# A change to a kernel

A Trainium2 kernel in raw Bass. Each change is traced through the code before it is run; then its result is given, and at the end why.

## The inputs

From the reference program:

~~~python
kernel_name = 'mk_metaformer_d1_conv_nhwc512_r4_04e763'
~~~

The reference program's inputs, by name, type and shape:

~~~text
x: float32 [4, 32, 49, 128]
L0_conv_Wq: float32 [128, 128]
L0_conv_Wk: float32 [128, 128]
L0_conv_Wv: float32 [128, 128]
L0_conv_Wp: float32 [128, 128]
L0_conv_bp: float32 [128]
L0_conv_wq: float32 []
L0_conv_wk: float32 []
L0_conv_wv: float32 []
L0_conv_wa: float32 []
L0_conv_wp: float32 []
L0_ffn_Wg: float32 [128, 8]
L0_ffn_W1: float32 [8, 128, 512]
L0_ffn_b1: float32 [8, 512]
L0_ffn_W2: float32 [8, 512, 128]
L0_ffn_b2: float32 [8, 128]
~~~

## The kernel

This version passes the check below. Parts that the changes do not touch are left out, as marked.

~~~python
from contextlib import ExitStack
import concourse.bass as bass
from concourse import mybir
ALU = mybir.AluOpType
ACT = mybir.ActivationFunctionType
AX = mybir.AxisListType
F32 = mybir.dt.float32
BF16 = mybir.dt.bfloat16
F16 = mybir.dt.float16
class Steps:
    def __init__(self, engine, semaphore):
        self.engine, self.semaphore, self.base, self.count = engine, semaphore, 0, 0
    def mark(self, instruction):
        instruction.then_inc(self.semaphore, 1)
        self.count += 1
        return self.count
    def wait(self, mark):
        self.engine.wait_ge(self.semaphore, self.base + mark)
def metaformer_block(nc, x, Wq, Wk, Wv, Wp, bp, lif_w, Wg, W1, b1, W2, b2, out):
    T, B, N, C = x.shape
    TB = T * B
    E, _, HID = W1.shape
# ... lines 23 to 38 stand in the diff
            return ctx.enter_context(nc.sbuf_tensor(name, shape, dt))
# ... lines 40 to 92 stand in the diff
        ffn_in = sem("ffn_in")
        consts = sem("consts")
        dve = sem("dve_step")
        actst = sem("act_step")
        pools = sem("pool_step")
        lw_exp = sem("lw_exp")
        sg_ready = sem("sg_ready")
        w_turned = sem("w_turned")
        w_ready = sem("w_ready")
        wp_split = sem("wp_split")
        var_ready = sem("var_ready")
        std_ready = sem("std_ready")
# ... lines 105 to 126 stand in the diff
        logits_done = sem("logits_done")
        gate_in = sem("gate_in")
        gate_exp = sem("gate_exp")
        score_ready = sem("score_ready")
        up_done = sem("up_done")
        gelu_done = sem("gelu_done")
        down_done = sem("down_done")
        y_added = sem("y_added")
# ... lines 135 to 141 stand in the diff
                sp.dma_start(X[:, R * g:R * g + R, :], x_v[:, R * g:R * g + R, :]).then_inc(x_in[g], 16)
            sp.dma_start(W1_s[:], W1.rearrange("e c h -> c e h")).then_inc(ffn_in, 16)
            sp.dma_start(W2_s[:], W2.rearrange("e (b h) c -> h e b c", h=128)).then_inc(ffn_in, 16)
            sp.dma_start(b1r[:], b1.rearrange("e (b h) -> (e b) h", h=128)).then_inc(ffn_in, 16)
            sp.dma_start(b2b[:], b2.rearrange("e c -> (e c)").partition_broadcast(128)
                         .rearrange("p (e c) -> p e c", c=C)).then_inc(ffn_in, 16)
            for g in range(G):
                sp.wait_ge(x_in[g], 16)
                sp.sem_inc(x_ready, 1)
            for g in range(G):
                sp.wait_ge(out_ready, g + 1)
                sp.dma_start(out_v[:, R * g:R * g + R, :], X[:, R * g:R * g + R, :]).then_inc(stored, 16)
            sp.wait_ge(stored, 16 * G)
        @block.gpsimd
# ... lines 156 to 171 stand in the diff
            m = steps.mark(m1)
            steps.wait(m)
            pool.affine_select(out=mask[:], in_=mask[:], compare_op=ALU.is_ge, fill=0.0, base=D - 1,
# ... lines 175 to 194 stand in the diff
                for i, w in enumerate((Wq, Wk, Wv, Wp)):
                    act.dma_start(wrow[:, i, :], w).then_inc(w_in, 16)
                act.dma_start(lw[:], lif_w.partition_broadcast(128)).then_inc(w_in, 16)
                act.dma_start(bp_c[:], bp.rearrange("(c a) -> c a", a=1)).then_inc(w_in, 16)
                act.dma_start(Wg_s[:], Wg).then_inc(w_in, 16)
            act.wait_ge(w_in, 16 * 7)
            nc.scalar.activation(sg[:], lw[:], ACT.Exp, scale=-1.0).then_inc(lw_exp, 1)
# ... lines 202 to 266 stand in the diff
            for g in range(G):
                for c0, c1 in CUTS:
                    for e in range(E):
                        for hb in range(HB):
# ... lines 271 to 277 stand in the diff
        @block.vector
        def _(v):
            steps = Steps(v, dve)
            do = steps.mark
            do(v.memset(lneps1[:], LN1_EPS))
            do(v.memset(lneps2[:], LN2_EPS))
            def chain(ins):
                steps.wait(do(ins))
            v.wait_ge(lw_exp, 1)
            chain(v.tensor_scalar(osg[:], sg[:], 1.0, None, ALU.add))
            chain(v.reciprocal(sg[:], osg[:]))
# ... lines 289 to 388 stand in the diff
            ex = gt[:, 1]
            chain(v.tensor_reduce(g1[:, 1, :], ex, AX.X, ALU.add))
            def first_largest(src, m, hit):
                chain(v.tensor_reduce(m, src, AX.X, ALU.max))
                chain(v.tensor_tensor(gt[:, 2], src, bc(m), ALU.is_equal))
                chain(v.tensor_tensor(gt[:, 2], gt[:, 2], rk, ALU.mult))
                chain(v.tensor_reduce(g1[:, 5, :], gt[:, 2], AX.X, ALU.max))
                chain(v.tensor_tensor(hit, gt[:, 2], bc(g1[:, 5, :]), ALU.is_equal))
            first_largest(ex, g1[:, 2, :], gt[:, 3])
            chain(v.scalar_tensor_tensor(gt[:, 4], gt[:, 3], -2.0, ex, ALU.mult, ALU.add))
            first_largest(gt[:, 4], g1[:, 3, :], gt[:, 5])
            chain(v.tensor_tensor(g1[:, 2, :], g1[:, 2, :], g1[:, 3, :], ALU.add))
            chain(v.scalar_tensor_tensor(g1[:, 2, :], g1[:, 1, :], GATE_EPS, g1[:, 2, :], ALU.mult, ALU.add))
            chain(v.reciprocal(g1[:, 4, :], g1[:, 2, :]))
            chain(v.tensor_tensor(gt[:, 3], gt[:, 3], gt[:, 5], ALU.add))
            chain(v.tensor_tensor(gt[:, 4], gt[:, 3], ex, ALU.mult))
            chain(v.tensor_tensor(score[:], gt[:, 4], bc(g1[:, 4, :]), ALU.mult))
            v.wait_ge(ffn_in, 16 * 4)
            v.wait_ge(w_turned, 2)
            v.tensor_copy(b1c[:], PS[:, 1, 0:E * HB]).then_inc(score_ready, 1)
            v.wait_ge(xn_ready, 2 * G)
            k = 0
            for g in range(G):
# ... lines 412 to 425 stand in the diff
                        steps.wait(m)
                        v.sem_inc(y_added, 1)
                        k += 1
                v.sem_inc(out_ready, 1)
        @block.tensor
        def _(pe):
            pe.wait_ge(consts, NCONST)
            pe.wait_ge(w_in, 16 * 7)
            for i in range(4):
# ... lines 435 to 557 stand in the diff
                                      start=(hb == 0), stop=(hb == HB - 1))
                m.then_inc(down_done, 1)
            pe.wait_ge(score_ready, 1)
            items = [(g, c0, c1, e) for g in range(G) for c0, c1 in CUTS for e in range(E)]
            for k, it in enumerate(items):
                up(k, *it)
                if k:
                    down(k - 1, *items[k - 1])
            down(len(items) - 1, *items[-1])
_INS = ["x", "L0_conv_Wq", "L0_conv_Wk", "L0_conv_Wv", "L0_conv_Wp", "L0_conv_bp", "lif_w", "L0_ffn_Wg",
        "L0_ffn_W1", "L0_ffn_b1", "L0_ffn_W2", "L0_ffn_b2"]
def kernel(**inputs):
    import numpy as np
    import concourse.bacc as bacc
    from concourse import mybir as mb
    from concourse.bass_utils import run_bass_kernel_spmd
    lifs = [np.reshape(inputs[f"L0_conv_{n}"], (1,)) for n in ("wq", "wk", "wv", "wa", "wp")]
    inputs = {**inputs, "lif_w": np.concatenate(lifs)}
    nc = bacc.Bacc("TRN2", target_bir_lowering=False, num_devices=1)
    arrays, args = {}, []
    for name in _INS:
        a = np.ascontiguousarray(inputs[name])
        arrays[f"in_{name}"] = a
        args.append(nc.dram_tensor(f"in_{name}", a.shape, mb.dt.from_np(a.dtype), kind="ExternalInput").ap())
    out = nc.dram_tensor("out", inputs["x"].shape, mb.dt.float32, kind="ExternalOutput").ap()
# ... lines 583 to 585 left out
~~~

## The check

Each version is built for the chip and then run in the instruction-level simulator with its race detector on. The run must end, and the outputs must be finite and agree with the reference within bounds. A version can fail by a data race, a semaphore race, a deadlock, NaN or inf, wrong values, a read of memory that it has not written, or a refusal by the build. The simulator fills memory that was never written with NaN and refuses most reads of bytes that still belong to an earlier tile. The race detector takes semaphore waits and drains, with what follows from them, as order. Queue order serves between TensorE's matmuls and transposes, except in the row-tile case below; on another engine it does not order a compute instruction's write after an earlier compute instruction's read, whatever the distance. It also counts as data races, when nothing orders them, two engines on one PSUM bank and 32-partition quadrant, reads included; two matmuls from different row tiles of one tiling mode into one bank and quadrant; and two Pool instructions in which different Q7 cores both read or both write the same 16 partitions, the cores being counted from each operand's start partition. A wait on an engine's compute instruction covers its earlier compute instructions. Most reads of SBUF or PSUM bytes last written under another tensor's name are refused, padding included.

## Change 1, to the kernel above

~~~diff
--- before.py
+++ after.py
@@ -23,16 +23,54 @@
     HB = HID // 128
     HEADS = 8
     D = C // HEADS
-    R = 7
-    G = N // R
     NPAD = 64
     PAIRS = TB // 2
     LN1_EPS, LN2_EPS, GATE_EPS = 1e-6, 1e-5, 1e-6
-    assert C == 128 and TB == 128 and HID % 128 == 0 and N % R == 0 and N <= NPAD
+    TOK = TB * N
+    TILES = TOK // 128
+    R = 7
+    G = TILES // R
+    SB = 8
+    BLOCKS = TB // SB
+    BC = SB * N
+    LAG = 7
+    SLOTS = BLOCKS + LAG
+    assert C == 128 and TB == 128 and HID % 128 == 0 and TOK % (128 * R) == 0 and N <= NPAD and BC <= 512
     W = R * 128
-    CUTS = [(0, 512), (512, W)]
-    x_v = x.rearrange("t b n c -> (t b) n c")
-    out_v = out.rearrange("t b n c -> (t b) n c")
+    CUTS = [(0, 4), (4, R)]
+    BT = BLOCKS // T
+    x_v = x.rearrange("t b n c -> (t b n) c").rearrange("(k p) c -> p k c", p=128)
+    out_v = out.rearrange("t b n c -> (t b n) c").rearrange("(k p) c -> p k c", p=128)
+    def norm1_block(g):
+        return W * g // BC
+    def norm2_block(g):
+        return (W * (g + 1) - 1) // BC
+    norm1_slot = {g: norm1_block(g) - 3 for g in range(G)}
+    norm2_slot = {g: norm2_block(g) + LAG + 1 for g in range(G)}
+    END = max(norm2_slot.values()) + 2
+    def ring_items(slot):
+        got = []
+        for g in range(G):
+            if max(norm1_block(g) - 1, -1) == slot:
+                got += [("turn", 0, g, c) for c in range(2)]
+        if slot + 1 < BLOCKS:
+            got += [("qkv", w, slot + 1, 0) for w in range(3)]
+        if 0 <= slot + 1 - LAG < BLOCKS:
+            got.append(("qkv", 3, slot + 1 - LAG, 0))
+        for g in range(G):
+            if norm2_slot[g] + 1 == slot:
+                got += [("turn", 1, g, c) for c in range(2)]
+        return got
+    def norms(slot):
+        return ([(0, g) for g in range(G) if max(norm1_slot[g], -1) == slot]
+                + [(1, g) for g in range(G) if norm2_slot[g] == slot])
+    norm_order = [x for s in range(-1, END) for x in norms(s)]
+    norm_rank = {x: i for i, x in enumerate(norm_order)}
+    item_rank, ring = {}, {}
+    for s in range(-1, END):
+        ring[s] = ring_items(s)
+        for it in ring[s]:
+            item_rank[it] = len(item_rank)
     ctx = ExitStack()
     with ctx:
         def sb(name, shape, dt=F32):
@@ -40,53 +78,54 @@
         def sem(name):
             return ctx.enter_context(nc.semaphore(name))
         PS = ctx.enter_context(nc.psum_tensor("PS", [128, 8, 512], F32))
-        def banks(b, n, cols):
-            return PS[:, b:b + n, :].rearrange("p b c -> p (b c)")[:, 0:cols]
-        X = sb("X", [128, N, C])
+        RING, KVT_BANK, KV_BANK, Y_BANK, PERM_BANK = 0, 2, 3, 5, 7
+        X = sb("X", [128, TILES, C])
         XD = sb("XD", [128, R, C])
         XN = sb("XN", [128, R, C])
-        xT = sb("xT", [128, N, TB])
-        spikes = sb("spikes", [128, 3, TB, NPAD], BF16)
-        H = [sb(f"H{i}", [128, 3, W]) for i in range(2)]
-        V = sb("V", [128, 3 * R, B])
-        KT = [sb(f"KT{i}", [128, 4, 128], BF16) for i in range(2)]
-        VT = [sb(f"VT{i}", [128, 4, 128], BF16) for i in range(2)]
+        xT = sb("xT", [128, TOK])
+        spikes = [sb(f"spikes{i}", [128, 3, SB, NPAD], BF16) for i in range(2)]
+        H = [sb(f"H{i}", [128, SB, 4, N]) for i in range(3)]
+        U = sb("U", [128, 4, N])
+        VV = sb("VV", [128, 4, N])
+        OM = sb("OM", [128, 4, N])
+        KVT = [sb(f"KVT{i}", [128, 2, 4, 128], BF16) for i in range(2)]
         KV = [sb(f"KV{i}", [128, 4, 2, 128], BF16) for i in range(2)]
         Y = sb("Y", [128, C, PAIRS], F16)
-        ysp = [sb(f"ysp{i}", [128, W], BF16) for i in range(2)]
-        osp = [sb(f"osp{i}", [128, W], BF16) for i in range(2)]
+        HY = sb("HY", [128, N, B])
+        VY = sb("VY", [128, N, B])
+        ysp = [sb(f"ysp{i}", [128, B, N], BF16) for i in range(2)]
+        osp = sb("osp", [128, TOK], BF16)
         shift = sb("shift", [128, 2, 304], F16)
         mask = sb("mask", [128, HEADS, D])
         identf = sb("identf", [128, 128])
         identb = sb("identb", [128, 128], BF16)
-        ones = H[1][:, 0, 0:608].rearrange("p (a b) -> p a b", a=2)
-        wrow = H[1][:, 1, 0:512].rearrange("p (a b) -> p a b", a=4)
+        ones = HY[:].rearrange("p n b -> p (n b)")[:, 0:608].rearrange("p (a b) -> p a b", a=2)
+        wrow = HY[:].rearrange("p n b -> p (n b)")[:, 608:1120].rearrange("p (a b) -> p a b", a=4)
         wT = sb("wT", [128, 4, C])
         wpT = sb("wpT", [128, 3, C], BF16)
-        wres = sb("wres", [128, 2, C])
+        wres = VY[:].rearrange("p n b -> p (n b)")[:, 0:2 * C].rearrange("p (a b) -> p a b", a=2)
         bp_c = sb("bp_c", [128, 1])
         bsg = sb("bsg", [128, 1])
         lw = sb("lw", [128, 5])
         sg = sb("sg", [128, 5])
         osg = sb("osg", [128, 5])
-        stats = sb("stats", [128, N, 6])
-        ln = sb("ln", [128, 6, N])
-        mean, rstd = ln[:, 0, :], ln[:, 5, :]
+        stats = sb("stats", [128, TILES, 6])
+        ln = sb("ln", [128, 2, 6, TILES])
         Wg_s = sb("Wg_s", [128, E])
         W1_s = sb("W1_s", [128, E, HID])
         W2_s = sb("W2_s", [128, E, HB, C])
         b1r = sb("b1r", [E * HB, 128])
         b1c = sb("b1c", [128, E * HB])
         b2b = sb("b2b", [128, E, C])
-        g1 = sb("g1", [128, 6, N])
+        g1 = sb("g1", [128, 6, TILES])
         rank = sb("rank", [128, E])
-        score = sb("score", [128, N, E])
+        score = sb("score", [128, TILES, E])
         lneps1 = sb("lneps1", [128, 1])
         lneps2 = sb("lneps2", [128, 1])
-        free = spikes[:].rearrange("p w t n -> p (w t n)").bitcast(F32)
+        free = Y[:].rearrange("p c n -> p (c n)").bitcast(F32)
         hid = [free[:, i * HB * 512:(i + 1) * HB * 512].rearrange("p (b c) -> p b c", b=HB) for i in range(2)]
-        gt = free[:, 4096:4096 + 6 * N * E].rearrange("p (k n e) -> p k n e", k=6, e=E)
-        XD2 = free[:, 8192:9216].rearrange("p (k a c) -> p k a c", k=2, c=C)
+        gt = osp[:].bitcast(F32)[:, 0:6 * TILES * E].rearrange("p (k n e) -> p k n e", k=6, e=E)
+        XD2 = H[0][:].rearrange("p s w n -> p (s w n)")[:, 0:1024].rearrange("p (k a c) -> p k a c", k=2, c=C)
         x_in = [sem(f"x_in{g}") for g in range(G)]
         x_ready = sem("x_ready")
         w_in = sem("w_in")
@@ -105,22 +144,19 @@
         rstd_ready = sem("rstd_ready")
         xn_ready = sem("xn_ready")
         xt_turned = sem("xt_turned")
-        xt_copied = sem("xt_copied")
-        qkv_done = sem("qkv_done")
-        qkv_copied = sem("qkv_copied")
-        h_used = sem("h_used")
+        ring_done = sem("ring_done")
+        ring_copied = sem("ring_copied")
+        block_done = sem("block_done")
         kvt_turned = sem("kvt_turned")
-        kt_copied = sem("kt_copied")
-        vt_copied = sem("vt_copied")
+        kvt_copied = sem("kvt_copied")
         kv_done = sem("kv_done")
         kv_masked = sem("kv_masked")
         y_done = sem("y_done")
         y_copied = sem("y_copied")
         perm_done = sem("perm_done")
         perm_copied = sem("perm_copied")
+        hy_used = sem("hy_used")
         ysp_ready = sem("ysp_ready")
-        wp_done = sem("wp_done")
-        wp_copied = sem("wp_copied")
         osp_ready = sem("osp_ready")
         osp_turned = sem("osp_turned")
         res_added = sem("res_added")
@@ -135,7 +171,7 @@
         out_ready = sem("out_ready")
         stored = sem("stored")
         block = ctx.enter_context(nc.Block())
-        NW_DMAS = 10
+        PERM = [(n, min(n + 14, N)) for n in range(0, N, 14)]
         @block.sync
         def _(sp):
             for g in range(G):
@@ -156,16 +192,22 @@
         def _(pool):
             steps = Steps(pool, pools)
             steps.mark(pool.memset(ones, 1.0))
-            steps.mark(pool.memset(spikes[:, :, :, N:NPAD], 0.0))
+            steps.mark(pool.memset(spikes[0][:, :, :, N:NPAD], 0.0))
+            steps.mark(pool.memset(spikes[1][:, :, :, N:NPAD], 0.0))
             pool.memset(Y[:], 0.0).then_inc(consts, 1)
-            steps.wait(2)
+            steps.wait(3)
             one = ones[:, 0, 0:128]
             pool.affine_select(out=identf[:], in_=one, compare_op=ALU.is_equal, fill=0.0, base=0,
                                pattern=[[-1, 128]], channel_multiplier=1).then_inc(consts, 1)
             pool.affine_select(out=identb[:], in_=one, compare_op=ALU.is_equal, fill=0.0, base=0,
                                pattern=[[-1, 128]], channel_multiplier=1).then_inc(consts, 1)
             pool.affine_select(out=shift[:], in_=ones, compare_op=ALU.is_equal, fill=0.0, base=127,
-                               pattern=[[-64, 2], [-1, 304]], channel_multiplier=1).then_inc(consts, 1)
+                               pattern=[[-64, 2], [-1, 304]], channel_multiplier=1).then_inc(pools, 1)
+            steps.count += 1
+            steps.wait(steps.count)
+            pool.memset(shift[64:128, 0, :], 0.0).then_inc(consts, 1)
+            pool.memset(shift[0:64, 1, :], 0.0).then_inc(consts, 1)
+            pool.wait_ge(consts, 5)
             m1 = pool.affine_select(out=mask[:], in_=ones[:, 0, 0:128].rearrange("p (h d) -> p h d", d=D),
                                     compare_op=ALU.is_ge, fill=0.0, base=0,
                                     pattern=[[-D, HEADS], [0, D]], channel_multiplier=1)
@@ -175,20 +217,18 @@
                                pattern=[[D, HEADS], [0, D]], channel_multiplier=-1).then_inc(consts, 1)
             pool.iota(rank[:], pattern=[[-1, E]], base=E, channel_multiplier=0,
                       allow_small_or_imprecise_dtypes=True).then_inc(consts, 1)
-            for phase in range(2):
-                pool.wait_ge(rstd_ready, phase + 1)
-                for g in range(G):
-                    rows = X[:, R * g:R * g + R, :]
-                    bc = lambda c: c[:, R * g:R * g + R].unsqueeze(2).to_broadcast([128, R, C])
-                    k = phase * G + g
-                    if k:
-                        pool.wait_ge(xn_ready, k)
-                    m = steps.mark(pool.tensor_tensor(XD[:], rows, bc(mean), ALU.subtract))
-                    steps.wait(m)
-                    if k:
-                        pool.wait_ge(xt_turned, k)
-                    pool.tensor_tensor(XN[:], XD[:], bc(rstd), ALU.mult).then_inc(xn_ready, 1)
-        NCONST = 6
+            for k, (phase, g) in enumerate(norm_order):
+                rows = X[:, R * g:R * g + R, :]
+                bc = lambda row: ln[:, phase, row, R * g:R * g + R].unsqueeze(2).to_broadcast([128, R, C])
+                pool.wait_ge(rstd_ready, k + 1)
+                if k:
+                    pool.wait_ge(xn_ready, k)
+                m = steps.mark(pool.tensor_tensor(XD[:], rows, bc(0), ALU.subtract))
+                steps.wait(m)
+                if k:
+                    pool.wait_ge(xt_turned, k)
+                pool.tensor_tensor(XN[:], XD[:], bc(5), ALU.mult).then_inc(xn_ready, 1)
+        NCONST = 7
         @block.scalar
         def _(act):
             with nc.allow_non_contiguous_dma(reason="a column of biases"):
@@ -202,65 +242,65 @@
             act.wait_ge(w_turned, 1)
             nc.scalar.activation(wT[:].rearrange("p a c -> p (a c)"), PS[:, 0, :], ACT.Copy).then_inc(w_ready, 1)
             act.wait_ge(sg_ready, 1)
-            def spread(phase, eps):
-                act.wait_ge(var_ready, phase + 1)
-                nc.scalar.activation(ln[:, 4, :], ln[:, 3, :], ACT.Sqrt, bias=eps, scale=1.0 / C).then_inc(std_ready, 1)
-            def copy_turned(g, k):
-                act.wait_ge(xt_turned, k + 1)
-                nc.scalar.activation(xT[:, R * g:R * g + R, :].rearrange("p n t -> p (n t)"),
-                                     banks(6, 2, W), ACT.Copy).then_inc(xt_copied, 1)
-            spread(0, lneps1[:])
-            copy_turned(0, 0)
-            for g in range(G):
-                if g + 1 < G:
-                    copy_turned(g + 1, g + 1)
-                if g >= 2:
-                    act.wait_ge(h_used, g - 1)
-                for w in range(3):
-                    act.wait_ge(qkv_done, 3 * g + w + 1)
-                    nc.scalar.activation(H[g % 2][:, w, :], banks(2 * w, 2, W), ACT.Copy,
-                                         scale=sg[:, w:w + 1]).then_inc(qkv_copied, 1)
-            NI = PAIRS // 4
-            def y_copy(i):
-                act.wait_ge(y_done, i + 1)
-                for par in range(2):
-                    rows = slice(64 * par, 64 * par + N)
-                    src = PS[rows, 4:6, :].rearrange("p b (i h c) -> p (b i) h c", i=2, h=2)[:, :, par, :]
-                    nc.scalar.activation(Y[rows, :, 4 * i:4 * i + 4].rearrange("p c i -> p i c"), src,
-                                         ACT.Copy).then_inc(y_copied, 1)
-            for i in range(NI):
-                act.wait_ge(kvt_turned, 2 * i + 2)
+            def spread(phase, g):
+                act.wait_ge(var_ready, norm_rank[phase, g] + 1)
+                cols = slice(R * g, R * g + R)
+                nc.scalar.activation(ln[:, phase, 4, cols], ln[:, phase, 3, cols], ACT.Sqrt,
+                                     bias=(lneps1, lneps2)[phase][:], scale=1.0 / C).then_inc(std_ready, 1)
+            def copy_item(item):
+                kind, w, b, c = item
+                n = item_rank[item]
+                act.wait_ge(ring_done, n + 1)
+                bank = PS[:, RING + n % 2, :]
+                if kind == "turn":
+                    k0, k1 = (R * b + x for x in CUTS[c])
+                    nc.scalar.activation(xT[:, 128 * k0:128 * k1], bank[:, 0:128 * (k1 - k0)],
+                                         ACT.Copy).then_inc(ring_copied, 1)
+                    return
+                slot = b + (LAG if w == 3 else 0)
+                if slot >= 3:
+                    act.wait_ge(block_done, slot - 2)
+                dst = H[slot % 3][:, :, w, :]
+                src = bank[:, 0:BC].rearrange("p (s n) -> p s n", n=N)
+                if w == 3:
+                    nc.scalar.activation(dst, src, ACT.Identity, scale=sg[:, 4:5],
+                                         bias=bsg[:, 0:1]).then_inc(ring_copied, 1)
+                else:
+                    nc.scalar.activation(dst, src, ACT.Copy, scale=sg[:, w:w + 1]).then_inc(ring_copied, 1)
+            def copy_kvt(i):
+                act.wait_ge(kvt_turned, i + 1)
                 if i >= 2:
                     act.wait_ge(kv_done, i - 1)
-                nc.scalar.activation(VT[i % 2][:].rearrange("p a c -> p (a c)"), PS[:, 1, :],
-                                     ACT.Copy).then_inc(vt_copied, 1)
-                if i:
-                    y_copy(i - 1)
-            y_copy(NI - 1)
-            def copy_perm(g):
-                act.wait_ge(perm_done, g + 1)
-                if g >= 2:
-                    act.wait_ge(ysp_ready, g - 1)
-                for par in range(2):
-                    dst = H[g % 2][:, 0, :].rearrange("p (r a) -> p r a", a=2)[:, :, par]
-                    nc.scalar.activation(dst, PS[:, par, 0:W // 2], ACT.Copy,
-                                         scale=sg[:, 3:4]).then_inc(perm_copied, 1)
-            def copy_wp(g):
-                act.wait_ge(wp_done, g + 1)
-                if g >= 2:
-                    act.wait_ge(osp_ready, g - 1)
-                nc.scalar.activation(H[g % 2][:, 1, :], banks(2, 2, W), ACT.Identity, scale=sg[:, 4:5],
-                                     bias=bsg[:, 0:1]).then_inc(wp_copied, 1)
-            act.wait_ge(h_used, G)
-            for g in range(G + 1):
-                if g < G:
-                    copy_perm(g)
-                if g:
-                    copy_wp(g - 1)
-            spread(1, lneps2[:])
-            act.wait_ge(qkv_done, 3 * G)
-            for g in range(G):
-                copy_turned(g, G + g)
+                nc.scalar.activation(KVT[i % 2][:].rearrange("p w a c -> p (w a c)"), PS[:, KVT_BANK, :].bitcast(BF16),
+                                     ACT.Copy).then_inc(kvt_copied, 1)
+            def copy_y(i):
+                for half in range(2):
+                    act.wait_ge(y_done, 2 * i + half + 1)
+                    for par in range(2):
+                        rows = slice(64 * par, 64 * par + N)
+                        src = PS[rows, Y_BANK + half, :].rearrange("p (i h c) -> p i h c", i=2, h=2)[:, :, par, :]
+                        p0 = 4 * i + 2 * half
+                        nc.scalar.activation(Y[rows, :, p0:p0 + 2].rearrange("p c i -> p i c"), src,
+                                             ACT.Copy, scale=D ** -0.5).then_inc(y_copied, 1)
+            def copy_perm(t):
+                if t:
+                    act.wait_ge(hy_used, t)
+                for c, (n0, n1) in enumerate(PERM):
+                    act.wait_ge(perm_done, len(PERM) * t + c + 1)
+                    k = n1 - n0
+                    src = PS[:, PERM_BANK, 0:k * B].rearrange("p (n h j) -> p n h j", n=k, h=2)
+                    dst = HY[:, n0:n1, :].rearrange("p n (j h) -> p n h j", h=2)
+                    nc.scalar.activation(dst, src, ACT.Copy, scale=sg[:, 3:4]).then_inc(perm_copied, 1)
+            for slot in range(-1, END):
+                for x_ in norms(slot):
+                    spread(*x_)
+                for it in ring[slot]:
+                    copy_item(it)
+                if 1 <= slot <= BLOCKS:
+                    copy_kvt(slot - 1)
+                    copy_y(slot - 1)
+                    if slot % BT == 0:
+                        copy_perm(slot // BT - 1)
             act.wait_ge(gate_in, 1)
             nc.scalar.activation(gt[:, 1], gt[:, 0], ACT.Exp).then_inc(gate_exp, 1)
             k = 0
@@ -271,7 +311,8 @@
                             act.wait_ge(up_done, k + 1)
                             if k >= 2 * HB:
                                 act.wait_ge(down_done, k // HB - 1)
-                            nc.scalar.activation(hid[(k // HB) % 2][:, hb, 0:c1 - c0], PS[:, hb, 0:c1 - c0],
+                            cols = slice(0, 128 * (c1 - c0))
+                            nc.scalar.activation(hid[(k // HB) % 2][:, hb, cols], PS[:, hb, cols],
                                                  ACT.Gelu, bias=b1c[:, e * HB + hb:e * HB + hb + 1]
                                                  ).then_inc(gelu_done, 1)
                             k += 1
@@ -289,100 +330,115 @@
             chain(v.tensor_scalar(osg[:], sg[:], -1.0, 1.0, ALU.mult, ALU.add))
             v.wait_ge(w_in, 16 * 7)
             v.tensor_tensor(bsg[:], bp_c[:], sg[:, 4:5], ALU.mult).then_inc(sg_ready, 1)
-            def ln_math(phase):
-                s = stats[:].rearrange("p n s -> p s n")
-                a = do(v.tensor_tensor(ln[:, 1, :], s[:, 1, :], s[:, 4, :], ALU.subtract))
-                b = do(v.tensor_tensor(ln[:, 0, :], s[:, 1, :], s[:, 4, :], ALU.add))
-                c = do(v.tensor_tensor(ln[:, 2, :], s[:, 2, :], s[:, 5, :], ALU.add))
+            def norm_stats(phase, g):
+                for k in range(R * g, R * g + R):
+                    last = do(v.bn_stats(stats[:, k, :], X[:, k, :]))
+                steps.wait(last)
+                s = stats[:, R * g:R * g + R, :].rearrange("p n s -> p s n")
+                l = ln[:, phase, :, R * g:R * g + R]
+                a = do(v.tensor_tensor(l[:, 1, :], s[:, 1, :], s[:, 4, :], ALU.subtract))
+                b = do(v.tensor_tensor(l[:, 0, :], s[:, 1, :], s[:, 4, :], ALU.add))
+                c = do(v.tensor_tensor(l[:, 2, :], s[:, 2, :], s[:, 5, :], ALU.add))
                 steps.wait(a)
-                d = do(v.tensor_tensor(ln[:, 1, :], ln[:, 1, :], ln[:, 1, :], ALU.mult))
-                steps.wait(d)
-                v.scalar_tensor_tensor(ln[:, 3, :], ln[:, 1, :], C / 4.0, ln[:, 2, :], ALU.mult,
+                d = do(v.tensor_tensor(l[:, 1, :], l[:, 1, :], l[:, 1, :], ALU.mult))
+                chain(v.tensor_scalar(l[:, 0, :], l[:, 0, :], 0.5, None, ALU.mult))
+                v.scalar_tensor_tensor(l[:, 3, :], l[:, 1, :], C / 4.0, l[:, 2, :], ALU.mult,
                                        ALU.add).then_inc(var_ready, 1)
-                steps.wait(b)
-                chain(v.tensor_scalar(ln[:, 0, :], ln[:, 0, :], 0.5, None, ALU.mult))
-                v.wait_ge(std_ready, phase + 1)
-                v.reciprocal(ln[:, 5, :], ln[:, 4, :]).then_inc(rstd_ready, 1)
-            for g in range(G):
-                v.wait_ge(x_ready, g + 1)
-                for r in range(R):
-                    last = do(v.bn_stats(stats[:, R * g + r, :], X[:, R * g + r, :]))
-            steps.wait(last)
-            ln_math(0)
+            def norm_spread(phase, g):
+                l = ln[:, phase, :, R * g:R * g + R]
+                v.wait_ge(std_ready, norm_rank[phase, g] + 1)
+                v.reciprocal(l[:, 5, :], l[:, 4, :]).then_inc(rstd_ready, 1)
+            def add_residual(g):
+                v.wait_ge(osp_turned, g + 1)
+                rows = X[:, R * g:R * g + R, :].rearrange("p n c -> p (n c)")
+                v.wait_ge(xn_ready, norm_rank[0, g] + 1)
+                v.tensor_tensor(rows, PS[:, PERM_BANK, :].bitcast(BF16)[:, 0:W], rows,
+                                ALU.add).then_inc(res_added, 1)
+                v.wait_ge(res_added, g + 1)
             v.wait_ge(w_ready, 1)
             WpT = wT[:, 3, :]
             chain(v.tensor_copy(wpT[:, 0, :], WpT))
             chain(v.tensor_tensor(wres[:, 0, :], WpT, wpT[:, 0, :], ALU.subtract))
             chain(v.tensor_copy(wpT[:, 1, :], wres[:, 0, :]))
             chain(v.tensor_tensor(wres[:, 1, :], wres[:, 0, :], wpT[:, 1, :], ALU.subtract))
-            v.tensor_copy(wpT[:, 2, :], wres[:, 1, :]).then_inc(wp_split, 1)
-            def lif(h, rows, parts, out_ap, in_ap, done):
-                hv = h.rearrange("p (r t b) -> p r t b", t=T, b=B)
-                vv = V[:, 0:rows, :]
-                left = None
-                for t in range(T):
-                    if t:
-                        steps.wait(left)
-                        for n, (r0, r1, w) in enumerate(parts):
-                            last = do(v.scalar_tensor_tensor(hv[:, r0:r1, t, :], vv[:, r0:r1, :], osg[:, w:w + 1],
-                                                             hv[:, r0:r1, t, :], ALU.mult, ALU.add))
-                        steps.wait(last)
-                    if t < T - 1:
-                        left = do(v.scalar_tensor_tensor(vv, hv[:, :, t, :], 1.0, hv[:, :, t, :], ALU.is_lt,
-                                                         ALU.mult))
-                return v.tensor_scalar(out_ap, in_ap, 1.0, None, ALU.is_ge).then_inc(done, 1)
-            v.wait_ge(consts, NCONST)
-            for g in range(G):
-                v.wait_ge(qkv_copied, 3 * g + 3)
-                lif(H[g % 2][:].rearrange("p w c -> p (w c)"), 3 * R, [(w * R, w * R + R, w) for w in range(3)],
-                    spikes[:, :, :, R * g:R * g + R].rearrange("p w t n -> p w n t"),
-                    H[g % 2][:].rearrange("p w (n t) -> p w n t", t=TB), h_used)
-            NI = PAIRS // 4
+            m = do(v.tensor_copy(wpT[:, 2, :], wres[:, 1, :]))
+            steps.wait(m)
+            do(v.memset(OM[:], 1.0))
+            do(v.memset(U[:], 0.0))
+            steps.wait(steps.count)
+            for w, col in enumerate((0, 1, 2, 4)):
+                do(v.tensor_scalar(OM[:, w, :], OM[:, w, :], osg[:, col:col + 1], None, ALU.mult))
+            v.memset(VY[:], 0.0).then_inc(wp_split, 1)
+            steps.wait(steps.count)
             def mask_kv(i):
                 v.wait_ge(kv_done, i + 1)
                 if i >= 2:
-                    v.wait_ge(y_done, i - 1)
-                src = PS[:, 2:4, :].rearrange("p h (i c) -> p h i c", i=4)
+                    v.wait_ge(y_done, 2 * i - 2)
+                src = PS[:, KV_BANK:KV_BANK + 2, :].rearrange("p h (i c) -> p h i c", i=4)
                 dst = KV[i % 2][:].rearrange("p i h c -> p h i c")
                 mb = mask[:].rearrange("p h d -> p (h d)").unsqueeze(1).to_broadcast([128, 8, 128])
                 mb = mb.rearrange("p (h i) c -> p h i c", h=2)
                 v.tensor_tensor(dst, src, mb, ALU.mult).then_inc(kv_masked, 1)
-            for i in range(NI):
-                v.wait_ge(kvt_turned, 2 * i + 1)
-                if i >= 2:
-                    v.wait_ge(kv_done, i - 1)
-                v.tensor_copy(KT[i % 2][:].rearrange("p a c -> p (a c)"), PS[:, 0, :]).then_inc(kt_copied, 1)
-                if i:
-                    mask_kv(i - 1)
-            mask_kv(NI - 1)
-            for g in range(G + 2):
-                if g < G:
-                    v.wait_ge(perm_copied, 2 * g + 2)
-                    if g >= 2:
-                        v.wait_ge(wp_done, g - 1)
-                    lif(H[g % 2][:, 0, :], R, [(0, R, 3)], ysp[g % 2][:], H[g % 2][:, 0, :], ysp_ready)
-                if 1 <= g <= G:
-                    v.wait_ge(wp_copied, g)
-                    if g >= 3:
-                        v.wait_ge(osp_turned, g - 2)
-                    lif(H[(g - 1) % 2][:, 1, :], R, [(0, R, 4)], osp[(g - 1) % 2][:], H[(g - 1) % 2][:, 1, :],
-                        osp_ready)
-                if g >= 2:
-                    k = g - 2
-                    v.wait_ge(osp_turned, k + 1)
-                    rows = X[:, R * k:R * k + R, :].rearrange("p n c -> p (n c)")
-                    m = v.tensor_tensor(rows, PS[:, 4, :].bitcast(BF16)[:, 0:W], rows, ALU.add)
-                    m.then_inc(res_added, 1)
-                    v.wait_ge(res_added, k + 1)
-                    for r in range(R):
-                        last = do(v.bn_stats(stats[:, R * k + r, :], X[:, R * k + r, :]))
-            steps.wait(last)
-            v.wait_ge(xn_ready, G)
-            ln_math(1)
-            bc = lambda a: a.unsqueeze(2).to_broadcast([128, N, E])
+            def y_lif(t):
+                v.wait_ge(perm_copied, len(PERM) * (t + 1))
+                if t >= 2:
+                    v.wait_ge(ring_done, item_rank["qkv", 3, BT * (t - 1) - 1, 0] + 1)
+                flat = lambda a: a[:].rearrange("p n b -> p (n b)")
+                chain(v.scalar_tensor_tensor(flat(HY), flat(VY), osg[:, 3:4], flat(HY), ALU.mult, ALU.add))
+                v.tensor_scalar(ysp[t % 2][:].rearrange("p b n -> p n b"), HY[:], 1.0, None,
+                                ALU.is_ge).then_inc(ysp_ready, 1)
+                v.scalar_tensor_tensor(flat(VY), flat(HY), 1.0, flat(HY), ALU.is_lt, ALU.mult).then_inc(hy_used, 1)
+                v.wait_ge(hy_used, t + 1)
+            v.wait_ge(consts, NCONST)
+            for slot in range(-1, END):
+                if 0 <= slot < SLOTS:
+                    lo = 0 if slot < BLOCKS else 3
+                    hi = 4 if slot >= LAG else 3
+                    h, cur = H[slot % 3], slice(lo, hi)
+                    last = ("qkv", 3, slot - LAG, 0) if slot >= LAG else ("qkv", 2, slot, 0)
+                    v.wait_ge(ring_copied, item_rank[last] + 1)
+                    for st in range(SB):
+                        flat = lambda a: a.rearrange("p w n -> p (w n)")
+                        m = do(v.tensor_tensor(flat(h[:, st, cur, :]), flat(U[:, cur, :]), flat(h[:, st, cur, :]),
+                                               ALU.add))
+                        if st == 3 and 1 <= slot <= BLOCKS:
+                            mask_kv(slot - 1)
+                        steps.wait(m)
+                        m = do(v.scalar_tensor_tensor(flat(VV[:, cur, :]), flat(h[:, st, cur, :]), 1.0,
+                                                      flat(h[:, st, cur, :]), ALU.is_lt, ALU.mult))
+                        steps.wait(m)
+                        m = do(v.tensor_tensor(flat(U[:, cur, :]), flat(VV[:, cur, :]), flat(OM[:, cur, :]), ALU.mult))
+                        if st == 5:
+                            if slot % BT == 1 and 0 < slot // BT <= T:
+                                y_lif(slot // BT - 1)
+                        steps.wait(m)
+                    if slot < BLOCKS:
+                        if slot >= 2:
+                            v.wait_ge(y_done, 2 * (slot - 1))
+                        out_s = spikes[slot % 2][:, :, :, 0:N]
+                        m = v.tensor_scalar(out_s, h[:, :, 0:3, :].rearrange("p s w n -> p w s n"), 1.0, None,
+                                            ALU.is_ge)
+                        m.then_inc(block_done, 1)
+                    if slot >= LAG:
+                        ob = slot - LAG
+                        m = v.tensor_scalar(osp[:, BC * ob:BC * ob + BC].rearrange("p (s n) -> p s n", n=N),
+                                            h[:, :, 3, :], 1.0, None, ALU.is_ge)
+                        m.then_inc(osp_ready, 1)
+                        if slot >= BLOCKS:
+                            v.wait_ge(osp_ready, ob + 1)
+                            v.sem_inc(block_done, 1)
+                for phase, g in norms(slot):
+                    if phase == 0:
+                        v.wait_ge(x_ready, g + 1)
+                    else:
+                        add_residual(g)
+                    norm_stats(phase, g)
+                for x_ in norms(slot):
+                    norm_spread(*x_)
+            bc = lambda a: a.unsqueeze(2).to_broadcast([128, TILES, E])
             v.wait_ge(logits_done, 1)
-            lg = PS[:, 0, 0:N * E].rearrange("p (n e) -> p n e", e=E)
-            rk = rank[:].unsqueeze(1).to_broadcast([128, N, E])
+            lg = PS[:, 0, 0:TILES * E].rearrange("p (n e) -> p n e", e=E)
+            rk = rank[:].unsqueeze(1).to_broadcast([128, TILES, E])
             chain(v.tensor_reduce(g1[:, 0, :], lg, AX.X, ALU.max))
             v.tensor_tensor(gt[:, 0], lg, bc(g1[:, 0, :]), ALU.subtract).then_inc(gate_in, 1)
             v.wait_ge(gate_exp, 1)
@@ -412,14 +468,14 @@
                 for c0, c1 in CUTS:
                     for e in range(E):
                         v.wait_ge(down_done, k + 1)
-                        for c in range((c1 - c0) // 128):
-                            n = R * g + c0 // 128 + c
+                        for c in range(c1 - c0):
+                            n = R * g + c0 + c
                             sc = score[:, n, e:e + 1]
                             m = do(v.scalar_tensor_tensor(XD2[:, k % 2, c, :], b2b[:, e, :], sc, X[:, n, :],
                                                           ALU.mult, ALU.add))
                         steps.wait(m)
-                        for c in range((c1 - c0) // 128):
-                            n = R * g + c0 // 128 + c
+                        for c in range(c1 - c0):
+                            n = R * g + c0 + c
                             sc = score[:, n, e:e + 1]
                             m = do(v.scalar_tensor_tensor(X[:, n, :], PS[:, 4 + k % 2, c * 128:c * 128 + 128], sc,
                                                           XD2[:, k % 2, c, :], ALU.mult, ALU.add))
@@ -435,123 +491,129 @@
                 m = pe.transpose(PS[:, 0, i * 128:i * 128 + 128], wrow[:, i, :], identf[:])
             m.then_inc(w_turned, 1)
             pe.wait_ge(w_ready, 1)
-            def turn(k):
-                pe.wait_ge(xn_ready, k + 1)
-                if k:
-                    pe.wait_ge(xt_copied, k)
-                for r in range(R):
-                    m = pe.transpose(banks(6, 2, W)[:, r * 128:r * 128 + 128], XN[:, r, :], identf[:])
-                m.then_inc(xt_turned, 1)
-            turn(0)
-            for g in range(G):
-                if g + 1 < G:
-                    turn(g + 1)
-                pe.wait_ge(xt_copied, g + 1)
-                for w in range(3):
-                    if g:
-                        pe.wait_ge(qkv_copied, 3 * (g - 1) + w + 1)
-                    src = xT[:, R * g:R * g + R, :].rearrange("p n t -> p (n t)")
-                    for c0, c1 in CUTS:
-                        m = pe.matmul(banks(2 * w, 2, W)[:, c0:c1], wT[:, w, :], src[:, c0:c1], start=True,
-                                      stop=True)
-                    m.then_inc(qkv_done, 1)
-            NI = PAIRS // 4
+            def ring_item(item):
+                kind, w, b, c = item
+                n = item_rank[item]
+                bank = PS[:, RING + n % 2, :]
+                if n >= 2:
+                    pe.wait_ge(ring_copied, n - 1)
+                if kind == "turn":
+                    k0, k1 = CUTS[c]
+                    pe.wait_ge(xn_ready, norm_rank[w, b] + 1)
+                    for r in range(k0, k1):
+                        m = pe.transpose(bank[:, (r - k0) * 128:(r - k0) * 128 + 128], XN[:, r, :], identf[:])
+                    m.then_inc(ring_done, 1)
+                    if c:
+                        pe.wait_ge(ring_done, n + 1)
+                        pe.sem_inc(xt_turned, 1)
+                elif w < 3:
+                    g = (BC * (b + 1) - 1) // W
+                    pe.wait_ge(ring_copied, item_rank["turn", 0, g, 1] + 1)
+                    pe.matmul(bank[:, 0:BC], wT[:, w, :], xT[:, BC * b:BC * b + BC], start=True,
+                              stop=True).then_inc(ring_done, 1)
+                else:
+                    t = b // BT
+                    pe.wait_ge(ysp_ready, t + 1)
+                    src = ysp[t % 2][:, SB * (b % BT):SB * (b % BT) + SB, :].rearrange("p b n -> p (b n)")
+                    for part in range(3):
+                        m = pe.matmul(bank[:, 0:BC], wpT[:, part, :], src, start=(part == 0), stop=(part == 2))
+                    m.then_inc(ring_done, 1)
             def pair(w, p):
-                return spikes[:, w, 2 * p:2 * p + 2, :].rearrange("p h n -> p (h n)")
+                p *= 2
+                return spikes[p // SB % 2][:, w, p % SB:p % SB + 2, :].rearrange("p h n -> p (h n)")
             def turn_kv(i):
-                for bank, w, copied in ((0, 1, kt_copied), (1, 2, vt_copied)):
-                    if i:
-                        pe.wait_ge(copied, i)
+                pe.wait_ge(block_done, i + 1)
+                if i:
+                    pe.wait_ge(kvt_copied, i)
+                bank = PS[:, KVT_BANK, :].bitcast(BF16)
+                for w in range(2):
                     for a in range(4):
-                        m = pe.matmul(PS[:, bank, a * 128:a * 128 + 128], pair(w, 4 * i + a), identb[:],
-                                      start=True, stop=True)
-                    m.then_inc(kvt_turned, 1)
+                        k = (w * 4 + a) * 128
+                        m = pe.transpose(bank[:, k:k + 128], pair(1 + w, 4 * i + a), identb[:])
+                m.then_inc(kvt_turned, 1)
             def key_value(i):
-                pe.wait_ge(kt_copied, i + 1)
-                pe.wait_ge(vt_copied, i + 1)
+                pe.wait_ge(kvt_copied, i + 1)
                 if i:
                     pe.wait_ge(kv_masked, i)
                 for a in range(4):
                     for par in range(2):
                         rows = slice(64 * par, 64 * par + N)
-                        m = pe.matmul(PS[:, 2 + par, a * 128:a * 128 + 128], KT[i % 2][rows, a, :],
-                                      VT[i % 2][rows, a, :], start=True, stop=True)
+                        m = pe.matmul(PS[:, KV_BANK + par, a * 128:a * 128 + 128], KVT[i % 2][rows, 0, a, :],
+                                      KVT[i % 2][rows, 1, a, :], start=True, stop=True)
                 m.then_inc(kv_done, 1)
             def query(i):
                 pe.wait_ge(kv_masked, i + 1)
-                if i:
-                    pe.wait_ge(y_copied, 2 * i)
-                for a in range(4):
-                    m = pe.matmul(PS[:, 4 + a // 2, (a % 2) * 256:(a % 2) * 256 + 256], pair(0, 4 * i + a),
-                                  KV[i % 2][:, a, :, :].rearrange("p h c -> p (h c)"), start=True, stop=True)
-                m.then_inc(y_done, 1)
-            pe.wait_ge(h_used, G)
-            turn_kv(0)
-            for i in range(NI):
-                if i + 1 < NI:
-                    turn_kv(i + 1)
-                key_value(i)
-                if i:
-                    query(i - 1)
-            query(NI - 1)
-            def permute(g):
-                if g:
-                    pe.wait_ge(perm_copied, 2 * g)
-                for par in range(2):
-                    for r in range(R):
-                        n = R * g + r
+                for half in range(2):
+                    if i:
+                        pe.wait_ge(y_copied, 4 * (i - 1) + 2 * half + 2)
+                    for a in range(2):
+                        m = pe.matmul(PS[:, Y_BANK + half, a * 256:a * 256 + 256], pair(0, 4 * i + 2 * half + a),
+                                      KV[i % 2][:, 2 * half + a, :, :].rearrange("p h c -> p (h c)"), start=True,
+                                      stop=True)
+                    m.then_inc(y_done, 1)
+            perm_bank_users = [0, 0]
+            def permute(t):
+                pe.wait_ge(y_copied, 4 * BT * (t + 1))
+                if perm_bank_users[1]:
+                    pe.wait_ge(res_added, perm_bank_users[1])
+                for n0, n1 in PERM:
+                    if perm_bank_users[0]:
+                        pe.wait_ge(perm_copied, perm_bank_users[0])
+                    perm_bank_users[0] += 1
+                    for n in range(n0, n1):
                         chans = range(128 * n // N, (128 * n + 127) // N + 1)
-                        for ch in chans:
-                            s = N * ch - 128 * n
-                            m = pe.matmul(PS[:, par, r * PAIRS:(r + 1) * PAIRS], shift[:, par, 127 - s:255 - s],
-                                          Y[:, ch, :], start=(ch == chans[0]), stop=(ch == chans[-1]))
-                m.then_inc(perm_done, 1)
-            def project(g):
-                pe.wait_ge(ysp_ready, g + 1)
-                if g:
-                    pe.wait_ge(wp_copied, g)
-                for c0, c1 in CUTS:
-                    for part in range(3):
-                        m = pe.matmul(banks(2, 2, W)[:, c0:c1], wpT[:, part, :], ysp[g % 2][:, c0:c1],
-                                      start=(part == 0), stop=(part == 2))
-                m.then_inc(wp_done, 1)
+                        for par in range(2):
+                            col = ((n - n0) * 2 + par) * (B // 2)
+                            for ch in chans:
+                                s = N * ch - 128 * n
+                                m = pe.matmul(PS[:, PERM_BANK, col:col + B // 2],
+                                              shift[:, par, 127 - s:255 - s],
+                                              Y[:, ch, t * B // 2:(t + 1) * B // 2], start=(ch == chans[0]),
+                                              stop=(ch == chans[-1]))
+                    m.then_inc(perm_done, 1)
             def turn_out(g):
-                pe.wait_ge(osp_ready, g + 1)
-                if g:
-                    pe.wait_ge(res_added, g)
+                pe.wait_ge(osp_ready, norm2_block(g) + 1)
+                if perm_bank_users[0]:
+                    pe.wait_ge(perm_copied, perm_bank_users[0])
+                if perm_bank_users[1]:
+                    pe.wait_ge(res_added, perm_bank_users[1])
+                perm_bank_users[1] += 1
                 for r in range(R):
-                    m = pe.transpose(PS[:, 4, :].bitcast(BF16)[:, r * 128:r * 128 + 128],
-                                     osp[g % 2][:, r * 128:r * 128 + 128], identb[:])
+                    k = R * g + r
+                    m = pe.transpose(PS[:, PERM_BANK, :].bitcast(BF16)[:, r * 128:r * 128 + 128],
+                                     osp[:, k * 128:k * 128 + 128], identb[:])
                 m.then_inc(osp_turned, 1)
-            pe.wait_ge(y_copied, 2 * NI)
             pe.wait_ge(wp_split, 1)
-            for g in range(G + 2):
-                if g < G:
-                    permute(g)
-                if 1 <= g <= G:
-                    project(g - 1)
-                if g >= 2:
-                    turn_out(g - 2)
+            for slot in range(-1, END):
+                for phase, g in norms(slot):
+                    if phase:
+                        turn_out(g)
+                for it in ring[slot]:
+                    ring_item(it)
+                if 1 <= slot <= BLOCKS:
+                    turn_kv(slot - 1)
+                    key_value(slot - 1)
+                    query(slot - 1)
+                    if slot % BT == 0:
+                        permute(slot // BT - 1)
             pe.wait_ge(ffn_in, 16 * 4)
+            pe.wait_ge(ring_copied, len(item_rank))
             pe.transpose(PS[:, 1, 0:E * HB], b1r[:], identf[0:E * HB, 0:E * HB]).then_inc(w_turned, 1)
-            for g in range(G):
-                turn(G + g)
-            pe.wait_ge(xt_copied, 2 * G)
-            for n in range(N):
-                m = pe.matmul(PS[:, 0, n * E:n * E + E], xT[:, n, :], Wg_s[:], start=True, stop=True)
+            for n in range(TILES):
+                m = pe.matmul(PS[:, 0, n * E:n * E + E], xT[:, n * 128:n * 128 + 128], Wg_s[:], start=True, stop=True)
             m.then_inc(logits_done, 1)
             def up(k, g, c0, c1, e):
-                src = xT[:, R * g:R * g + R, :].rearrange("p n t -> p (n t)")[:, c0:c1]
+                src = xT[:, 128 * (R * g + c0):128 * (R * g + c1)]
                 for hb in range(HB):
                     if k:
                         pe.wait_ge(gelu_done, HB * (k - 1) + hb + 1)
-                    pe.matmul(PS[:, hb, 0:c1 - c0], W1_s[:, e, hb * 128:hb * 128 + 128], src, start=True,
+                    pe.matmul(PS[:, hb, 0:128 * (c1 - c0)], W1_s[:, e, hb * 128:hb * 128 + 128], src, start=True,
                               stop=True).then_inc(up_done, 1)
             def down(k, g, c0, c1, e):
                 pe.wait_ge(gelu_done, HB * (k + 1))
                 if k >= 2:
                     pe.wait_ge(y_added, k - 1)
-                for c in range((c1 - c0) // 128):
+                for c in range(c1 - c0):
                     for hb in range(HB):
                         m = pe.matmul(PS[:, 4 + k % 2, c * 128:c * 128 + 128],
                                       hid[k % 2][:, hb, c * 128:c * 128 + 128], W2_s[:, e, hb, :],
~~~

### Trace

1. The diff, hunk by hunk.
   - Constants: token tiles (`TILES`), blocks of `SB = 8` time-batch rows, `LAG`, and the schedule functions `ring_items`, `norms`, `norm_rank` and `item_rank`.
   - Buffers: `XD`/`XN` stay single. `spikes`, `KVT`, `KV` and `ysp` are doubled, `H` is tripled, and `U`, `VV`, `OM`, `HY`, `VY` are new. `ones`, `wrow` and `wres` become views of `HY`/`VY`; `hid` of `Y`, `gt` of `osp`, `XD2` of `H[0]`.
   - PSUM: a ring in banks 0 and 1, then `KVT_BANK` 2, KV 3 and 4, Y 5 and 6, `PERM_BANK` 7.
   - Semaphores: `ring_done`, `ring_copied`, `block_done`, `kvt_copied` and `hy_used` replace several others.
   - Pool: two more memsets of `shift`, `NCONST = 7`, norms in `norm_order`.
   - Scalar: a slot loop of `spread`, `copy_item`, `copy_kvt`, `copy_y`, `copy_perm`.
   - Vector: `norm_stats` per group, then a slot loop with `mask_kv` at `st == 3`, `y_lif` at `st == 5`, and norms at the end.
   - Tensor: a slot loop of `turn_out`, ring items, `turn_kv`, `key_value`, `query`, `permute`.
   - FFN: `CUTS` now count tiles, and the slices are adapted.

2. Sizes. `shift` is 304 wide and is read at `127 - s:255 - s`. The lowest s is -(N-1), so the top index is 254 + N, and 304 covers it up to about N = 49 or 50. With N a multiple of 7, N = 49 fits. Then TOK = 6272, TILES = 49, G = 7, BLOCKS = 16, BC = 392, W = 896. `BC <= 512` holds. T does not enter the norm schedule.

3. Schedule. `norm1_block` for g = 0..6 is 0, 2, 4, 6, 9, 11, 13. `norm1_slot` is -3, -1, 1, 3, 6, 8, 10, with the first raised to -1. `norm2_block` is 2, 4, 6, 9, 11, 13, 15, so `norm2_slot` is 10, 12, 14, 17, 19, 21, 23 and END = 25. Phase 0 turns stand in slots -1, 1, 3, 5, 8, 10, 12. Phase 1 turns stand in slots 11, 13, 15, 18, 20, 22, 24.

4. Ring ranks. Slot -1: turn g0 is 0 and 1, qkv block 0 is 2, 3, 4. Slot 0: qkv block 1 is 5, 6, 7. Slot 1: turn g1 is 8 and 9, qkv block 2 is 10, 11, 12. Item n uses bank n % 2 and waits `ring_copied >= n - 1`, so item n-2 has left the bank. The reuse of banks is guarded.

5. Pool constants. Increments of `consts` are `Y`, `identf`, `identb`, two `shift` memsets, `mask` and `rank`, which makes 7 and equals `NCONST`. The half memsets start at partitions 64 and 0, so cores count afresh. `steps.wait(steps.count)` stands before them and `pool.wait_ge(consts, 5)` after, which isolates them from 128-partition neighbours.

6. `norm_stats` order. b writes `l[:, 0, :]`, and the in-place `tensor_scalar(l[:, 0, :] ...)` reads it. Before that read stands only `steps.wait(a)`, and b is the mark after a; the old `steps.wait(b)` is gone. Is this an unordered read? Instructions c and d stand between. The Trainium skill's Vector engine page says a directly following read is stale, and that a semaphore wait or one intervening Vector instruction removes this. The check's wording denies queue order at any distance only for a write after a read. This is a possible race, left open.

7. Slot -1. The vector engine runs norms (0,0) and (0,1): `var_ready` reaches 2, Scalar's two spreads pass, `rstd_ready` reaches 2. Pool writes `XN` for rank 0, Tensor issues items 0 and 1, and `xt_turned` becomes 1. Pool then writes rank 1. Items 2 to 4 follow the copies. Nothing blocks.

8. Slot 0. No norm falls here. Scalar copies items 5 to 7. The vector engine waits for `ring_copied` 5 (item 4) and finishes block 0, so `block_done` = 1. `mask_kv` is not called at slot 0. Nothing blocks.

9. Slot 1 on Scalar. The loop begins with `for x_ in norms(slot): spread(*x_)`. `norms(1)` is [(0, 2)], rank 2, so it executes `act.wait_ge(var_ready, 3)` before any `copy_item` of slot 1. `ring_copied` stands at 8, for items 0 to 7.

10. Slot 1 on Vector. Who gives the third `var_ready`? Only `norm_stats(0, 2)`, which stands after the `st` loop of slot 1. Inside that loop, at `st == 3`, `mask_kv(0)` executes `v.wait_ge(kv_done, 1)`. The vector engine needs item 7, which is copied, and reaches that wait.

11. Slot 1 on Tensor. Ring items come before `turn_kv(0)` and `key_value(0)`. Item 8 needs `ring_copied >= 7`, met; item 9 needs 8, met, and `xn_ready` 2 is met. Item 10 is `("qkv", 0, 2, 0)`. It needs `ring_copied >= 9`, and its turn wait asks for `item_rank["turn", 0, 1, 1] + 1` = 10. Both need Scalar to copy item 8 or 9. Could another increment serve? `ring_copied` is incremented only in `copy_item`. Tensor stops at item 10.

12. The cycle is closed. Scalar waits for `var_ready` 3 from Vector; Vector waits for `kv_done` 1 from Tensor; Tensor waits for `ring_copied` 9 from Scalar. Each wait precedes its partner's producer in program order, so no timing avoids it.

13. A second cycle lies later. `norm_order` puts (0, 6) at rank 6 and (1, 0) at rank 7. Yet turn (1, 0) is in slot 11 and turn (0, 6) in slot 12. Tensor in slot 11 would wait for `xn_ready` 8. Pool's multiplication for k = 7 waits `xt_turned` 7, and only six turns precede. That also stops for ever.

14. Aliases up to slot 1. `ones` and `wrow` in `HY` are read before `copy_perm`, which follows `perm_done` and so `consts`. `wres` in `VY` is overwritten after `steps.wait(m)`. Neither adds a fault before the stop.

15. Weighing. The cycle in slot 1 is certain on every schedule. The unwaited read in `norm_stats` comes earlier, but has two Vector instructions between writer and reader, so it is only possible. The forecast is a hang, with a data race as the alternative.

Verdict before the run: it deadlocks (chance of passing: 2 in 100).

### Result

The version failed with a data race.

~~~text
RaceCondition: Single-core race (core 0)
READ(ln) without proper synchronization with prior op WRITE(ln) which is DVE instruction #27, but this READ is only synchronized with DVE instructions through #26.
Prior Instruction I-2032 : DVE TensorTensor out=[dt.float32@ln_set:[[588, 128], [1, 7]]] in=[dt.float32@stats_set+1:[[294, 128], [6, 7]], dt.float32@stats_set+4:[[294, 128], [6, 7]]] op=AluOpType.add  update:S[dve_step]++1
Current Instruction I-2036 : DVE TensorScalarPtr out=[dt.float32@ln_set:[[588, 128], [1, 7]]] in=[dt.float32@ln_set:[[588, 128], [1, 7]], 0.5] op0=AluOpType.mult reverse0=False op1=AluOpType.bypass reverse1=False apply_transpose=False is_tensor_scalar_addr=False is_scalar_tensor_tensor=False is_tensor_tensor_scan=False negate_second_output=False  update:S[dve_step]++1
~~~

## Trying a fix

Step 6 found it: instruction 27 is b, writing `l[:, 0, :]`, and the halving reads it after `steps.wait(a)`, which counts 26. Waiting on c covers both. The stops of steps 12 and 13 are certain next, so `spread` and the phase 0 turns are moved as well.

~~~diff
--- before.py
+++ after.py
@@ -52,5 +52,5 @@
         got = []
         for g in range(G):
-            if max(norm1_block(g) - 1, -1) == slot:
+            if max(norm1_block(g) - 2, -1) == slot:
                 got += [("turn", 0, g, c) for c in range(2)]
         if slot + 1 < BLOCKS:
@@ -293,6 +293,7 @@
                     nc.scalar.activation(dst, src, ACT.Copy, scale=sg[:, 3:4]).then_inc(perm_copied, 1)
             for slot in range(-1, END):
-                for x_ in norms(slot):
-                    spread(*x_)
+                if slot < 0:
+                    for x_ in norms(slot):
+                        spread(*x_)
                 for it in ring[slot]:
                     copy_item(it)
@@ -302,4 +303,7 @@
                     if slot % BT == 0:
                         copy_perm(slot // BT - 1)
+                if slot >= 0:
+                    for x_ in norms(slot):
+                        spread(*x_)
             act.wait_ge(gate_in, 1)
             nc.scalar.activation(gt[:, 1], gt[:, 0], ACT.Exp).then_inc(gate_exp, 1)
@@ -340,5 +344,5 @@
                 b = do(v.tensor_tensor(l[:, 0, :], s[:, 1, :], s[:, 4, :], ALU.add))
                 c = do(v.tensor_tensor(l[:, 2, :], s[:, 2, :], s[:, 5, :], ALU.add))
-                steps.wait(a)
+                steps.wait(c)
                 d = do(v.tensor_tensor(l[:, 1, :], l[:, 1, :], l[:, 1, :], ALU.mult))
                 chain(v.tensor_scalar(l[:, 0, :], l[:, 0, :], 0.5, None, ALU.mult))
~~~

Waiting on c covers a, b and c. From slot 0 on, Scalar serves the ring and `copy_y` before it waits for `var_ready`, which opens the slot 1 cycle. Phase 0 turns now stand in slots -1, 0, 2, 4, 7, 9 and 11, so (0, 6) precedes (1, 0). The main doubt is values: the new recurrence carries `U` through every time-batch row, where the old one stepped over T. That may fail, unless few spikes make it harmless. Chance of passing: 52 in 100.

The patched version passed the check.

The run confirms that no race, stop or value error remains in the check; the patched version was not run on a chip. Waiting for c is real order and cures the fault. It holds d back until b and c finish; `steps.wait(b)` before the halving would also do. From slot 0 on, `spread` gives up its early place. "certain next" rests on the trace: no run tested those hunks alone. The forecast's doubt about values did not come true in the check. The patch leaves the changed recurrence as it is, and also the new `scale=D ** -0.5` in `copy_y`, so the pass shows only that the outputs stay within the bounds.

## Why change 1 failed

The check's rule decides: waits and drains are order, and queue order serves between TensorE's matmuls and transposes, except in the row-tile case, so this Vector read needs a wait or a drain that covers its writer. Before the change, `steps.wait(d)` and `steps.wait(b)` gave it.

On a chip, the Trainium skill's Vector engine page reports for trn2 that one intervening Vector instruction removes the stale read; here there are two. It adds that AWS's compiler still wants a semaphore.

The trace in hindsight. Step 6 left the pair "a possible race, left open", and step 15 ranked it "only possible". The chip measurement about an intervening instruction was allowed to soften a check that takes waits and drains as order. The missing wait is visible on every schedule, and slot -1 comes before slot 1. Step 7 holds as to stops; the detector stopped in the first norm call that it names.

The cycle of steps 9 to 12 holds on paper in the failing version; no run reached it. The patched version lacks it, since `spread` follows `copy_item`, `copy_kvt` and `copy_y` from slot 0 on. Step 13's second cycle also recounts correctly, though no run showed it. With the phase 0 turns moved, (0, 6) stands in slot 11 ahead of turn (1, 0), so Pool's `xt_turned` wait can be met. The message's stride 588 = 2 · 6 · 49 confirms step 2's N = 49.

To carry over. When a change reorders Vector arithmetic or drops waits, list for each read the mark of its writer and the highest mark that the waits and drains before it cover, those on other semaphores included. A writer left uncovered fails this check at its first execution, so it ranks before a deadlock in a later slot.
